# A change to a kernel

A Trainium2 kernel in Tile for eight cores. Each change is traced through the code before it is run; then its result is given, and at the end why.

## The inputs

From the reference program:

~~~python
kernel_name = 'mk_prb_d1_jaxref_r4_f7141c'
~~~

The reference program's inputs, by name, type and shape, before any split over the cores:

~~~text
L0_attn_input_tensor: bfloat16 [8, 512, 256]
L0_attn_ln_gamma: bfloat16 [256]
L0_attn_ln_beta: bfloat16 [256]
L0_attn_W_in: bfloat16 [256, 1160]
L0_attn_b_in: bfloat16 [1160]
L0_attn_A_log: bfloat16 [8]
L0_attn_D_skip: bfloat16 [8]
L0_attn_dt_bias: bfloat16 [8]
L0_attn_W_out: bfloat16 [512, 256]
L0_attn_b_out: bfloat16 [256]
L0_ffn_Wq: bfloat16 [256, 256]
L0_ffn_bq: bfloat16 [256]
L0_ffn_Wk: bfloat16 [256, 256]
L0_ffn_bk: bfloat16 [256]
L0_ffn_Wv: bfloat16 [256, 256]
L0_ffn_bv: bfloat16 [256]
L0_ffn_Wo: bfloat16 [256, 256]
L0_ffn_bo: bfloat16 [256]
L0_ffn_router_w: bfloat16 [256, 1]
L0_ffn_router_b: bfloat16 [1]
L0_ffn_W1: bfloat16 [4, 256, 1024]
L0_ffn_b1: bfloat16 [4, 1024]
L0_ffn_W2: bfloat16 [4, 1024, 256]
L0_ffn_b2: bfloat16 [4, 256]
L0_ffn_ln1_g: bfloat16 [256]
L0_ffn_ln1_b: bfloat16 [256]
L0_ffn_ln2_g: bfloat16 [256]
L0_ffn_ln2_b: bfloat16 [256]
~~~

## The kernel

This version passes the check below. Parts that the changes do not touch are left out, as marked.

~~~python
from concourse import bass, mybir
from concourse.bass import MemoryType
from concourse.libnrt import PhysicalAddress, physical_to_logical_core_id
from concourse.replica_groups import get_dma_mask_from_physical
BF = mybir.dt.bfloat16
F32 = mybir.dt.float32
F16 = mybir.dt.float16
I32 = mybir.dt.int32
ACT = mybir.ActivationFunctionType
OP = mybir.AluOpType
AX = mybir.AxisListType
EPS = 1e-5
def input_shard_spec():
    return {"L0_attn_input_tensor": (("core_a", "core_b", "hbm"), None, None)}
def bc(ap, dim, n):
    s = list(ap.shape)
    return ap.unsqueeze(dim).broadcast_to(s[:dim] + [n] + s[dim:])
def to_rank0(arm):
    rank = arm.logical % 8
    chip = arm.pa.phys - arm.pa.phys % 8
    (dst,) = [c for c in range(chip, chip + 8) if physical_to_logical_core_id(c, arm.node_id_4) == arm.logical - rank]
    pa = PhysicalAddress.from_phys(dst, node_id=arm.node_id_4)
    return rank, pa, (0xFFFF if rank == 0 else get_dma_mask_from_physical(arm.pa.phys, dst))
def kernel(tc, ins, outs):
    nc = tc.nc
    V, S, T, G = nc.vector, nc.scalar, nc.tensor, nc.gpsimd
    A = {k[8:]: v for k, v in ins.items() if k.startswith("L0_attn_")}
    F = {k[7:]: v for k, v in ins.items() if k.startswith("L0_ffn_")}
# ... lines 29 to 32 left out
    with es:
        cst = es.enter_context(tc.tile_pool(name="cst", bufs=1))
        sm = es.enter_context(tc.tile_pool(name="sm", bufs=2))
        hp = es.enter_context(tc.tile_pool(name="hp", bufs=2))
        es_m = contextlib.ExitStack()
        es_a = contextlib.ExitStack()
        pha = es_a.enter_context(tc.tile_pool(name="pha", bufs=1))
        wk = es_a.enter_context(tc.tile_pool(name="wk", bufs=2))
        def ct(shape, dt, name):
            return cst.tile(shape, dt, name=name, tag=name)
        def at(shape, dt, name):
            return pha.tile(shape, dt, name=name, tag=name)
        one_bf = ct([128, 128], BF, "one_bf")
        V.memset(one_bf[:], 1.0)
        ident = ct([128, 128], BF, "ident")
        G.affine_select(out=ident[:], in_=one_bf[:], pattern=[[-1, 128]], compare_op=OP.is_equal, fill=0.0, base=0, channel_multiplier=1)
        x_sb = ct([128, 4, 256], BF, "x_sb")
        def load_w(name, src, eng, kd, n):
            t = (at if name in ("win", "wq", "wkk", "wv", "wout") else ct)([128, kd, n], BF, name)
            eng.dma_start(out=t[:], in_=src.rearrange("(k p) n -> p k n", p=128))
            return t
        vr = ct([16, 128], BF, "vr")
        def row(r, src, n):
            nc.sync.dma_start(out=vr[r:r + n, :], in_=src.rearrange("(r c) -> r c", c=128))
        def bcast(name, src, n):
            t = ct([128, n], BF, name)
            nc.sync.dma_start(out=t[:], in_=bc(src, 0, 128))
            return t
        for tb in range(4):
            (nc.sync if tb % 2 == 0 else nc.scalar).dma_start(out=x_sb[:, tb, :], in_=x_in[0, tb * 128:(tb + 1) * 128, :])
        wq = load_w("wq", F["Wq"][:, :], nc.scalar, 2, 256)
        wkk = load_w("wkk", F["Wk"][:, :], nc.scalar, 2, 256)
        row(0, A["ln_gamma"][:], 2)
        row(2, A["ln_beta"][:], 2)
        row(6, F["bq"][:], 2)
        row(8, F["bk"][:], 2)
        row(10, F["bv"][:], 2)
        win = at([128, 2, 1160], BF, "win")
        nc.sync.dma_start(out=win[:, :, 1024:1160], in_=A["W_in"][:, 1024:1160].rearrange("(k p) n -> p k n", p=128))
        row(4, A["b_in"][1024:1152], 1)
        nc.sync.dma_start(out=vr[5:6, 0:64], in_=A["b_in"][1088:1152].unsqueeze(0))
        nc.sync.dma_start(out=vr[5:6, 64:128], in_=A["b_in"][1024:1088].unsqueeze(0))
        dtb_b = bcast("dtb_b", A["dt_bias"][:], 8)
        binc_b = bcast("binc_b", A["b_in"][1024:1160], 136)
        alog_b = bcast("alog_b", A["A_log"][:], 8)
        vr2 = ct([32, 128], BF, "vr2")
        wv = load_w("wv", F["Wv"][:, :], nc.sync, 2, 256)
        nc.sync.dma_start(out=win[:, :, 512:1024], in_=A["W_in"][:, 512:1024].rearrange("(k p) n -> p k n", p=128))
        dsk_b = bcast("dsk_b", A["D_skip"][:], 8)
        bin_b = bcast("bin_b", A["b_in"][512:1024], 512)
        brow = ct([128, 1024], BF, "brow")
        G.memset(brow[:], 0.0)
        nc.sync.dma_start(out=brow[0:1, 0:512], in_=A["b_in"][0:512].unsqueeze(0))
        nc.sync.dma_start(out=win[:, :, 0:512], in_=A["W_in"][:, 0:512].rearrange("(k p) n -> p k n", p=128))
        wo = load_w("wo", F["Wo"][:, :], nc.sync, 2, 256)
        wout = load_w("wout", A["W_out"][:, :], nc.sync, 4, 256)
        nc.sync.dma_start(out=brow[0:1, 512:768], in_=F["bo"][:].unsqueeze(0))
        nc.sync.dma_start(out=brow[0:1, 768:1024], in_=A["b_out"][:].unsqueeze(0))
        nc.sync.dma_start(out=brow[1:2, 768:1024], in_=F["ln2_b"][:].unsqueeze(0))
        g1_b = bcast("g1_b", F["ln1_g"][:], 256)
        b1l_b = bcast("b1l_b", F["ln1_b"][:], 256)
# ... lines 94 to 102 left out
        for e in range(4):
            nc.sync.dma_start(out=w1[:, e], in_=F["W1"][e].rearrange("(k p) n -> p k n", p=128))
            nc.sync.dma_start(out=w2[:, e], in_=F["W2"][e].rearrange("(k p) n -> p k n", p=128))
        S.preload_act_table_set("natural_log_exp_and_others")
        one_h = ct([128, 128], F16, "one_h")
        G.memset(one_h[:], 1.0)
        ident_h = ct([128, 128], F16, "ident_h")
        G.affine_select(out=ident_h[:], in_=one_h[:], pattern=[[-1, 128]], compare_op=OP.is_equal, fill=0.0, base=0, channel_multiplier=1)
        row0 = ct([128, 128], BF, "row0")
        G.affine_select(out=row0[:], in_=one_bf[:], pattern=[[0, 128]], compare_op=OP.is_ge, fill=0.0, base=0, channel_multiplier=-1)
        row1 = ct([128, 128], BF, "row1")
        G.affine_select(out=row1[:], in_=one_bf[:], pattern=[[0, 128]], compare_op=OP.is_ge, fill=0.0, base=1, channel_multiplier=-1)
        tri_bf = ct([128, 128], BF, "tri_bf")
        G.affine_select(out=tri_bf[:], in_=one_bf[:], pattern=[[1, 128]], compare_op=OP.is_ge, fill=0.0, base=0, channel_multiplier=-1)
        tri_h = ct([128, 128], F16, "tri_h")
        G.affine_select(out=tri_h[:], in_=one_h[:], pattern=[[1, 128]], compare_op=OP.is_ge, fill=0.0, base=0, channel_multiplier=-1)
        u_h = ct([128, 128], F16, "u_h")
        G.affine_select(out=u_h[:], in_=one_h[:], pattern=[[-1, 128]], compare_op=OP.is_gt, fill=0.0, base=0, channel_multiplier=1)
        hm = ct([128, 8], F32, "hm")
        V.memset(hm[:], 1.0)
        G.affine_select(out=hm[:], in_=hm[:], pattern=[[-16, 8]], compare_op=OP.is_ge, fill=0.0, base=0, channel_multiplier=1)
        G.affine_select(out=hm[:], in_=hm[:], pattern=[[16, 8]], compare_op=OP.is_ge, fill=0.0, base=15, channel_multiplier=-1)
        hmx = ct([128, 2], F32, "hmx")
        V.tensor_reduce(out=hmx[:], in_=hm[:].rearrange("p (i j) -> p j i", j=2), axis=AX.X, op=OP.add)
        nhalf = ct([128, 8], F32, "nhalf")
        V.memset(nhalf[:], -0.5)
        def ln_stats(src, name, n):
            st = ct([128, n, 6], F32, name + "st")
            mv = ct([128, n, 2], F32, name + "mv")
            for i in range(n):
                V.bn_stats(out=st[:, i, :], in_=src(i))
            for i in range(n):
                V.bn_aggr(out=mv[:, i, :], in_=st[:, i, :])
            return mv
        psA = es_a.enter_context(tc.tile_pool(name="psA", bufs=3, space=MemoryType.PSUM))
        psS = es_a.enter_context(tc.tile_pool(name="psS", bufs=2, space=MemoryType.PSUM))
        psO = es_a.enter_context(tc.tile_pool(name="psO", bufs=1, space=MemoryType.PSUM))
        def pA(dt=F32, n=512):
            return psA.tile([128, n], dt, name="pA", tag="pA")
        def warm(n):
            wm = pA()
            for i in range(n):
                T.matmul(wm[:, 0:128], lhsT=one_bf[:], rhs=one_bf[:], start=True, stop=True)
        warm(44)
        mv = ln_stats(lambda i: x_sb[:, i, :], "x", 4)
        rs = ct([128, 8], F32, "rs")
        ve = ct([128, 8], F32, "ve")
        V.tensor_scalar(out=ve[:, 0:4], in0=mv[:, :, 1], scalar1=EPS, scalar2=None, op0=OP.add)
        V.scalar_tensor_tensor(out=ve[:, 4:8], in0=ve[:, 0:4], scalar=EPS, in1=mv[:, :, 1], op0=OP.mult, op1=OP.add)
        S.activation(out=ve[:], in_=ve[:], func=ACT.Ln)
        S.activation(out=rs[:], in_=ve[:], func=ACT.Exp, scale=-0.5)
        xn = ct([128, 4, 256], F32, "xn")
        xnb = at([128, 4, 256], BF, "xnb")
        nmb = at([128, 4, 256], BF, "nmb")
        for i in range(4):
            V.tensor_scalar(out=xnb[:, i, :], in0=x_sb[:, i, :], scalar1=mv[:, i, 0:1], scalar2=rs[:, i:i + 1], op0=OP.subtract, op1=OP.mult)
        es_m.enter_context(tc.manual_schedule(engines={mybir.EngineType.PE, mybir.EngineType.Activation}))
        xT = at([128, 2, 512], BF, "xT")
        uT = at([128, 2, 512], BF, "uT")
        for kd in range(2):
            pt = pA(BF, 1024)
            for tb in range(4):
                T.transpose(pt[:, tb * 128:(tb + 1) * 128], xnb[:, tb, kd * 128:(kd + 1) * 128], ident[:])
            if kd == 0:
                S.copy(out=xT[:, kd, :], in_=pt[:, 0:512])
            else:
                V.tensor_copy(out=xT[:, kd, :], in_=pt[:, 0:512])
        vc = ct([128, 16], F32, "vc")
        pt = pA(BF, 1024)
        T.transpose(pt[:, 0:12], vr[0:12, :], ident[0:12, 0:12])
        V.tensor_copy(out=vc[:, 0:12], in_=pt[:, 0:12])
        b1c = ct([128, 32], F32, "b1c")
        def do_b1c():
            pt = pA(BF, 1024)
            T.transpose(pt[:, 0:32], vr2[:], ident[0:32, 0:32])
            V.tensor_copy(out=b1c[:], in_=pt[:, 0:32])
        bq4 = ct([128, 2], F32, "bq4")
        V.tensor_scalar(out=bq4[:], in0=vc[:, 6:8], scalar1=0.25, scalar2=None, op0=OP.mult)
        qT = at([128, 2, 512], BF, "qT")
        kz = at([128, 2, 2, 512], BF, "kz")
        kT = at([128, 2, 512], BF, "kT")
        vaug = at([128, 4, 16, 17], BF, "vaug")
        G.memset(vaug[:, :, :, 16:17], 1.0)
        def proj_fm(w, m):
            p = pA()
            for kd in range(2):
                T.matmul(p[:], lhsT=w[:, kd, m * 128:(m + 1) * 128], rhs=xT[:, kd, :], start=(kd == 0), stop=(kd == 1))
            return p
        def do_q(m):
            p = proj_fm(wq, m)
            S.activation(out=qT[:, m, :], in_=p[:], func=ACT.Identity, bias=bq4[:, m:m + 1], scale=0.25)
        def do_k(m):
            p = proj_fm(wkk, m)
            V.tensor_scalar(out=kT[:, m, :], in0=p[:], scalar1=vc[:, 8 + m:9 + m], scalar2=None, op0=OP.add)
            for j in range(2):
                V.tensor_scalar(out=kz[:, j, m, :], in0=kT[:, m, :], scalar1=hmx[:, j:j + 1], scalar2=None, op0=OP.mult)
        def do_v(kb):
            p = pA()
            for kd in range(2):
                T.matmul(p[:, 0:256], lhsT=xT[:, kd, kb * 128:(kb + 1) * 128], rhs=wv[:, kd, :], start=(kd == 0), stop=(kd == 1))
            src = p[:, 0:256].rearrange("p (h d) -> p h d", d=16)
            if kb % 2 == 0:
                S.copy(out=vaug[:, kb, :, 0:16], in_=src)
            else:
                V.tensor_copy(out=vaug[:, kb, :, 0:16], in_=src)
        for i in range(4):
            V.tensor_scalar(out=nmb[:, i, :], in0=x_sb[:, i, :], scalar1=mv[:, i, 0:1], scalar2=rs[:, 4 + i:5 + i], op0=OP.subtract, op1=OP.mult)
        def do_uT():
            for kd in range(2):
                pt = pA(BF, 1024)
                for tb in range(4):
                    T.transpose(pt[:, tb * 128:(tb + 1) * 128], nmb[:, tb, kd * 128:(kd + 1) * 128], ident[:])
                if kd == 0:
                    V.tensor_scalar(out=uT[:, kd, :], in0=pt[:, 0:512], scalar1=vc[:, kd:kd + 1], scalar2=vc[:, 2 + kd:3 + kd], op0=OP.mult, op1=OP.add)
                else:
                    S.activation(out=uT[:, kd, :], in_=pt[:, 0:512], func=ACT.Identity, scale=vc[:, kd:kd + 1], bias=vc[:, 2 + kd:3 + kd])
        for i in range(4):
            G.tensor_scalar(out=xn[:, i, :], in0=x_sb[:, i, :], scalar1=mv[:, i, 0:1], scalar2=rs[:, i:i + 1], op0=OP.subtract, op1=OP.mult)
        btm = at([128, 4, 128], BF, "btm")
        G.memset(btm[:, :, 64:128], 0.0)
        dtp = ct([128, 4, 8], F32, "dtp")
        dbias = ct([128, 8], F32, "dbias")
        V.tensor_tensor(out=dbias[:], in0=binc_b[:, 128:136], in1=dtb_b[:], op=OP.add)
        dI = at([128, 8, 128], BF, "dI")
        G.tensor_tensor(out=dI[:], in0=bc(ident[:], 1, 8), in1=bc(dsk_b[:], 2, 128), op=OP.mult)
        aneg = ct([128, 8], F32, "aneg")
# ... lines 229 to 234 left out
        dtt = ct([128, 4, 8], F32, "dtt")
        dec = ct([128, 3, 4, 8], F32, "dec")
        def do_dt():
            for tb in range(4):
                p = pA()
                for kd in range(2):
                    T.matmul(p[:, 0:136], lhsT=uT[:, kd, tb * 128:(tb + 1) * 128], rhs=win[:, kd, 1024:1160], start=(kd == 0), stop=(kd == 1))
                V.tensor_tensor(out=dtp[:, tb, :], in0=p[:, 128:136], in1=dbias[:], op=OP.add)
                V.tensor_tensor(out=btm[:, tb, 0:64], in0=p[:, 0:64], in1=binc_b[:, 0:64], op=OP.add)
            V.scalar_tensor_tensor(out=dab[:], in0=dtf, scalar=-1.0, in1=dtf, op0=OP.mult, op1=OP.min)
            S.activation(out=dab[:], in_=dab[:], func=ACT.Exp)
            S.activation(out=dab[:], in_=dab[:], func=ACT.Ln, bias=1.0)
            V.scalar_tensor_tensor(out=dtv[:].rearrange("p a b -> p (a b)"), in0=dtf, scalar=0.0, in1=dab[:], op0=OP.max, op1=OP.add)
            V.tensor_tensor(out=dtt[:], in0=dtv[:], in1=bc(aneg[:], 1, 4), op=OP.mult)
            V.tensor_scalar(out=dta[:], in0=dtt[:], scalar1=-1.0, scalar2=-60000.0, op0=OP.mult, op1=OP.max)
            V.tensor_scalar(out=ldt[:], in0=dtv[:], scalar1=1e-30, scalar2=None, op0=OP.max)
            S.activation(out=lnd[:], in_=ldt[:], func=ACT.Ln)
            S.preload_act_table_set("exp_and_others")
        def do_dec():
            pd = pA()
            dflat = dta[:].rearrange("p a b -> p (a b)")
            T.matmul(pd[:, 0:32], lhsT=tri_h[:], rhs=dflat, start=True, stop=True)
            T.matmul(pd[:, 32:64], lhsT=u_h[:], rhs=dflat, start=True, stop=True)
            T.matmul(pd[:, 64:96], lhsT=one_h[:], rhs=dflat, start=True, stop=True)
            S.activation(out=dec[:].rearrange("p a b c -> p (a b c)"), in_=pd[:, 0:96], func=ACT.Exp)
        attn = ct([128, 4, 256], BF, "attn")
# ... lines 261 to 265 left out
        l1 = ct([128, 4, 2], F32, "l1")
        rs1 = ct([128, 4], F32, "rs1")
        def ln1_t(tb, ps, on_act):
            pt = ps(BF, 1024)
            for kd in range(2):
                T.transpose(pt[:, kd * 128:(kd + 1) * 128], attn[:, tb, kd * 128:(kd + 1) * 128], ident[:])
            for kd in range(2):
                if on_act and kd:
                    S.activation(out=aT[:, kd, tb * 128:(tb + 1) * 128], in_=pt[:, kd * 128:(kd + 1) * 128], func=ACT.Identity, bias=vc[:, 10 + kd:11 + kd])
                else:
                    V.tensor_scalar(out=aT[:, kd, tb * 128:(tb + 1) * 128], in0=pt[:, kd * 128:(kd + 1) * 128], scalar1=vc[:, 10 + kd:11 + kd], scalar2=None, op0=OP.add)
        def ln1_w(tb, ps):
            p = ps()
            T.matmul(p[:, 0:256], lhsT=row0[:], rhs=brow[:, 512:768], start=True, stop=False)
            for kd in range(2):
                T.matmul(p[:, 0:256], lhsT=aT[:, kd, tb * 128:(tb + 1) * 128], rhs=wo[:, kd, :], start=False, stop=(kd == 1))
            V.tensor_tensor(out=x1[:, tb, :], in0=p[:, 0:256], in1=xn[:, tb, :], op=OP.add)
            st = sm.tile([128, 6], F32, name="st", tag="st")
            V.bn_stats(out=st[:], in_=x1[:, tb, :])
            V.bn_aggr(out=l1[:, tb, :], in_=st[:])
        def rstd(dst, mvs, n):
            v2 = sm.tile([128, 4], F32, name="v2", tag="v2")
            V.tensor_scalar(out=v2[:, 0:n], in0=mvs, scalar1=EPS, scalar2=None, op0=OP.add)
            G.tensor_tensor(out=dst, in0=v2[:, 0:n], in1=nhalf[:, 0:n], op=OP.pow)
        def ln1_n(tb, on_act):
            V.scalar_tensor_tensor(out=x1[:, tb, :], in0=x1[:, tb, :], scalar=l1[:, tb, 0:1], in1=g1_b[:], op0=OP.subtract, op1=OP.mult)
            V.scalar_tensor_tensor(out=x1[:, tb, :], in0=x1[:, tb, :], scalar=rs1[:, tb:tb + 1], in1=b1l_b[:], op0=OP.mult, op1=OP.add)
            x1b = sm.tile([128, 256], BF, name="x1b", tag="x1b")
            if on_act:
                S.copy(out=x1b[:], in_=x1[:, tb, :])
            else:
                G.tensor_copy(out=x1b[:], in_=x1[:, tb, :])
            return x1b
        def ln1_x(tb, ps, x1b, on_act):
            pt = ps(BF, 1024)
            for kd in range(2):
                T.transpose(pt[:, kd * 128:(kd + 1) * 128], x1b[:, kd * 128:(kd + 1) * 128], ident[:])
            dst = x1T[:, :, tb * 128:(tb + 1) * 128]
            src = pt[:, 0:256].rearrange("p (k t) -> p k t", k=2)
            if on_act:
                S.copy(out=dst, in_=src)
            else:
                V.tensor_copy(out=dst, in_=src)
            kj = sm.tile([128, 256], F32, name="kj", tag="kj")
            V.scalar_tensor_tensor(out=kj[:], in0=x1[:, tb, :], scalar=1.0, in1=rw_b[:], op0=OP.mult, op1=OP.mult, accum_out=keys[:, tb:tb + 1])
        def router(half):
            hs = slice(half * 2, half * 2 + 2)
            kk = sm.tile([128, 2], F32, name="kk", tag="kk")
            V.tensor_scalar(out=kk[:], in0=keys[:, hs], scalar1=rb_b[:, 0:1], scalar2=None, op0=OP.add)
            ki = sm.tile([128, 2], I32, name="ki", tag="ki")
            kf = sm.tile([128, 2], F32, name="kf", tag="kf")
            gt = sm.tile([128, 2], F32, name="gt", tag="gt")
            V.tensor_copy(out=ki[:], in_=kk[:])
            V.tensor_copy(out=kf[:], in_=ki[:])
            V.tensor_tensor(out=gt[:], in0=kf[:], in1=kk[:], op=OP.is_gt)
            V.tensor_tensor(out=ki[:], in0=kf[:], in1=gt[:], op=OP.subtract)
            V.tensor_scalar(out=ki[:], in0=ki[:], scalar1=3, scalar2=None, op0=OP.bitwise_and)
            V.tensor_copy(out=kf[:], in_=ki[:])
            for e in range(4):
                V.tensor_scalar(out=msk[:, e, hs], in0=kf[:], scalar1=float(e), scalar2=None, op0=OP.is_equal)
        fill = []
        wcb = at([128, 2, 128], BF, "wcb")
        G.tensor_copy(out=wcb[:, :, 0:64], in_=win[:, :, 1088:1152])
        G.tensor_copy(out=wcb[:, :, 64:128], in_=win[:, :, 1024:1088])
        bT = at([128, 512], BF, "bT")
        cT = at([128, 512], BF, "cT")
        G.memset(bT[64:128, :], 0.0)
        def do_bc():
            p = pA()
            for kd in range(2):
                T.matmul(p[:], lhsT=win[:, kd, 1024:1152], rhs=uT[:, kd, :], start=(kd == 0), stop=(kd == 1))
            V.tensor_scalar(out=bT[0:64, :], in0=p[0:64, :], scalar1=vc[0:64, 4:5], scalar2=None, op0=OP.add)
            p = pA()
            for kd in range(2):
                T.matmul(p[:], lhsT=wcb[:, kd, :], rhs=uT[:, kd, :], start=(kd == 0), stop=(kd == 1))
            V.tensor_scalar(out=cT[:], in0=p[:], scalar1=vc[:, 5:6], scalar2=None, op0=OP.add)
        xs = at([128, 4, 512], BF, "xs")
        sz = at([128, 4, 512], BF, "sz")
        dtxe = at([128, 4, 512], BF, "dtxe")
        ded = ct([128, 4, 8], F32, "ded")
        def hv(ap):
            return ap.rearrange("p (h d) -> p h d", d=64)
        def do_xs(tb):
            if tb == 0:
                V.tensor_tensor(out=ded[:], in0=dec[:, 1], in1=dtv[:], op=OP.mult)
            p = pA()
            for kd in range(2):
                T.matmul(p[:], lhsT=uT[:, kd, tb * 128:(tb + 1) * 128], rhs=win[:, kd, 512:1024], start=(kd == 0), stop=(kd == 1))
            V.tensor_tensor(out=xs[:, tb, :], in0=p[:], in1=bin_b[:], op=OP.add)
            G.tensor_tensor(out=hv(dtxe[:, tb, :]), in0=hv(xs[:, tb, :]), in1=bc(ded[:, tb, :], 2, 64), op=OP.mult)
        def do_z(tb):
            p = pA()
            T.matmul(p[:], lhsT=row0[:], rhs=brow[:, 0:512], start=True, stop=False)
            for kd in range(2):
                T.matmul(p[:], lhsT=uT[:, kd, tb * 128:(tb + 1) * 128], rhs=win[:, kd, 0:512], start=False, stop=(kd == 1))
            th = wk.tile([128, 512], BF, name="th", tag="th")
            S.activation(out=th[:], in_=p[:], func=ACT.Tanh, scale=0.5)
            V.scalar_tensor_tensor(out=sz[:, tb, :], in0=th[:], scalar=1.0, in1=p[:], op0=OP.add, op1=OP.mult)
# ... lines 364 to 366 left out
        def do_dr(c):
            drs[c] = wk.tile([128, 8, 128], F16, name="dr", tag="dr")
            G.tensor_tensor(out=drs[c][:], in0=bc(tri_h[:], 1, 8), in1=bc(dta[:, c, :], 2, 128), op=OP.mult)
# ... lines 370 to 372 left out
        ys = {}
        def do_gm(c):
            cs = slice(c * 128, (c + 1) * 128)
            pg = pA()
            T.matmul(pg[:, 0:128], lhsT=bT[:, cs], rhs=cT[:, cs], start=True, stop=True)
            gms[c] = wk.tile([128, 128], BF, name="gm", tag="gm")
            V.tensor_tensor(out=gms[c][:], in0=pg[:, 0:128], in1=tri_bf[:], op=OP.mult)
        def do_L(c, hh):
            if hh == 0:
                Ls[c] = wk.tile([128, 8, 128], BF, name="L", tag="L")
                Ms[c] = wk.tile([128, 8, 128], BF, name="M", tag="M")
            L, M = Ls[c], Ms[c]
            pl = pA()
            T.matmul(pl[:], lhsT=u_h[:], rhs=drs[c][:, hh * 4:hh * 4 + 4, :].rearrange("p a b -> p (a b)"), start=True, stop=False)
            T.matmul(pl[:].rearrange("p (a b) -> p a b", a=4), lhsT=ident_h[:], rhs=bc(lnd[:, c, hh * 4:hh * 4 + 4], 2, 128), start=False, stop=True)
            S.activation(out=L[:, hh * 4:hh * 4 + 4, :].rearrange("p a b -> p (a b)"), in_=pl[:], func=ACT.Exp)
            V.tensor_tensor(out=M[:, hh * 4:hh * 4 + 4, :], in0=L[:, hh * 4:hh * 4 + 4, :], in1=bc(gms[c][:], 1, 4), op=OP.mult)
        yis = {}
        def do_yi(c):
            pi = pA()
            T.matmul(pi[:], lhsT=cT[:, c * 128:(c + 1) * 128], rhs=ss["bf"][:], start=True, stop=True)
            yis[c] = wk.tile([128, 512], BF, name="yi", tag="yi")
            V.tensor_tensor(out=hv(yis[c][:]), in0=hv(pi[:]), in1=bc(dec[:, 0, c, :], 2, 64), op=OP.mult)
        def do_y(c):
            py = pA()
            for h in range(8):
                hs = slice(h * 64, (h + 1) * 64)
                T.matmul(py[:, hs], lhsT=Ms[c][:, h, :], rhs=xs[:, c, hs], start=True, stop=False)
                T.matmul(py[:, hs], lhsT=dI[:, h, :], rhs=xs[:, c, hs], start=False, stop=True)
            y = ys[c] = wk.tile([128, 512], BF, name="y", tag="y")
            if c == 0:
                V.tensor_tensor(out=y[:], in0=py[:], in1=sz[:, c, :], op=OP.mult)
            else:
                V.tensor_tensor(out=y[:], in0=py[:], in1=yis[c][:], op=OP.add)
                V.tensor_tensor(out=y[:], in0=y[:], in1=sz[:, c, :], op=OP.mult)
        def do_yT(c):
            pt = pA(BF, 1024)
            for j in range(4):
                T.transpose(pt[:, j * 128:(j + 1) * 128], ys[c][:, j * 128:(j + 1) * 128], ident[:])
            S.mul(out=yT[:, :, c * 128:(c + 1) * 128], in_=pt[:, 0:512].rearrange("p (j t) -> p j t", j=4), mul=0.5)
        def do_state(c):
            ps = pA()
            T.matmul(ps[:], lhsT=btm[:, c, :], rhs=dtxe[:, c, :], start=True, stop=True)
            nf = wk.tile([128, 512], F32, name="st_f", tag="st_f")
            nb = wk.tile([128, 512], BF, name="st_bf", tag="st_bf")
            if ss["f"] is None:
                V.tensor_copy(out=nf[:], in_=ps[:])
            else:
                tmp = wk.tile([128, 512], F32, name="sttmp", tag="sttmp")
                G.tensor_tensor(out=hv(tmp[:]), in0=hv(ss["f"][:]), in1=bc(dec[:, 2, c, :], 2, 64), op=OP.mult)
                V.tensor_tensor(out=nf[:], in0=tmp[:], in1=ps[:], op=OP.add)
            G.tensor_copy(out=nb[:], in_=nf[:])
            ss["f"], ss["bf"] = nf, nb
        base = ct([128, 4, 256], F32, "base")
        xx = at([128, 4, 256], F32, "xx")
        def do_xx(i):
            G.tensor_tensor(out=xx[:, i, :], in0=x_sb[:, i, :], in1=xn[:, i, :], op=OP.add)
        def do_base(tb):
            p = pA()
            T.matmul(p[:, 0:256], lhsT=row1[:], rhs=brow[:, 768:1024], start=True, stop=False)
            for j in range(4):
                T.matmul(p[:, 0:256], lhsT=yT[:, j, tb * 128:(tb + 1) * 128], rhs=wout[:, j, :], start=False, stop=(j == 3))
            do_xx(tb)
            V.tensor_tensor(out=base[:, tb, :], in0=p[:, 0:256], in1=xx[:, tb, :], op=OP.add)
        o_sb = ct([128, 4, 16], F32, "o_rz")
        ptp = es_a.enter_context(tc.tile_pool(name="ptp", bufs=6))
# ... lines 439 to 441 left out
        bint = ct([1, 1], I32, "bint")
        def check_z(half):
            z = o_sb[:, half * 2:half * 2 + 2, :].rearrange("p a b -> p (a b)")
            V.tensor_reduce(out=lim[:, half, 0:1], in_=z, axis=AX.X, op=OP.max)
            V.tensor_reduce(out=lim[:, half, 1:2], in_=z, axis=AX.X, op=OP.min)
            V.tensor_scalar(out=bad[:, half:half + 1], in0=lim[:, half, 1:2], scalar1=1e-30, scalar2=None, op0=OP.is_lt)
            V.scalar_tensor_tensor(out=badb[:, half:half + 1], in0=lim[:, half, 0:1], scalar=1e20, in1=bad[:, half:half + 1], op0=OP.is_gt, op1=OP.add)
        def flag():
            pz = pA()
            for half in range(2):
                T.matmul(pz[0:1, 0:1], lhsT=one_bf[:, 0:1], rhs=badb[:, half:half + 1], start=(half == 0), stop=(half == 1))
            V.tensor_copy(out=bint[:], in_=pz[0:1, 0:1])
        def do_scores(half, m, j, kp):
            sc = [psS.tile([128, 2, 2, 256], F32, name="sc", tag="sc") for _ in range(2)]
# ... lines 456 to 461 left out
            for a in range(2):
                pt = ptp.tile([128, 2, 2, 256], BF, name="pt", tag="pt")
# ... lines 464 to 467 left out
        def do_pv(half, m, j, pts):
            if j == 0:
                os_[0] = psO.tile([128, 2, 8, 17], F32, name="o", tag="o")
            o = os_[0]
            for i in range(4):
                h8 = 2 * i + j
                for q in range(2):
                    for kb in range(4):
                        T.matmul(o[:, q, h8, :], lhsT=pts[kb // 2][i // 2][:, i % 2, kb % 2, q * 128:(q + 1) * 128], rhs=vaug[:, kb, m * 8 + h8, :], start=(kb == 0), stop=(kb == 3))
            if j == 1:
                qs = slice(half * 2, half * 2 + 2)
                rz = o_sb[:, qs, m * 8:m * 8 + 8]
                V.reciprocal(out=rz, in_=o[:, :, :, 16])
                V.tensor_tensor(out=attn[:, qs, m * 128:(m + 1) * 128].rearrange("p q (h d) -> p q h d", d=16), in0=o[:, :, :, 0:16], in1=bc(rz, 3, 16), op=OP.mult)
                if m == 1:
                    check_z(half)
        def relu(out, p, col, on_act):
            if on_act:
                S.activation(out=out, in_=p, func=ACT.Relu, bias=col)
            else:
                V.tensor_scalar(out=out, in0=p, scalar1=col, scalar2=0.0, op0=OP.add, op1=OP.max)
        def ffn0(e):
            box = {}
            def up(f2, late=False):
                if f2 == 0:
                    box["h"] = hp.tile([128, 8, 256], BF, name="hT", tag="hT")
                hT = box["h"]
                p = pA()
                for i in range(2):
                    f = f2 * 2 + i
                    for kd in range(2):
                        T.matmul(p[:, i * 256:(i + 1) * 256], lhsT=w1[:, e, kd, f * 128:(f + 1) * 128], rhs=x1T[:, kd, 0:256], start=(kd == 0), stop=(kd == 1))
                for i in range(2):
                    f = f2 * 2 + i
                    relu(hT[:, f, :], p[:, i * 256:(i + 1) * 256], b1c[:, e * 8 + f:e * 8 + f + 1], late or f % 3 == 0)
            def down(q):
                hT = box["h"]
                p = pA()
                T.matmul(p[:, 0:256], lhsT=row0[:], rhs=b2r[:, e * 256:(e + 1) * 256], start=True, stop=False)
                for f in range(8):
                    T.matmul(p[:, 0:256], lhsT=hT[:, f, q * 128:(q + 1) * 128], rhs=w2[:, e, f, :], start=False, stop=(f == 7))
                V.scalar_tensor_tensor(out=x1[:, q, :], in0=p[:, 0:256], scalar=msk[:, e, q:q + 1], in1=x1[:, q, :], op0=OP.mult, op1=OP.add)
            return [lambda late=False: up(0, late), lambda late=False: up(1, late), lambda late=False: up(2, late), lambda late=False: up(3, late), lambda: down(0), lambda: down(1)]
        def ln1(half, ps, on_act):
            a = half * 2
            box = []
            return [
                lambda: (ln1_t(a, ps, on_act), ln1_t(a + 1, ps, on_act)),
                lambda: (ln1_w(a, ps), ln1_w(a + 1, ps), rstd(rs1[:, a:a + 2], l1[:, a:a + 2, 1], 2)),
                lambda: box.extend((ln1_n(a, on_act), ln1_n(a + 1, on_act))),
                lambda: (ln1_x(a, ps, box[0], on_act), ln1_x(a + 1, ps, box[1], on_act)),
                lambda: router(half),
            ]
        def pF(dt=F32, n=1024):
            return psS.tile([128, 2 * n if dt == BF else 1024], dt, name="sc", tag="sc")
        def safe_softmax():
            rv = nc.values_load(bint[0:1, 0:1], min_val=0, max_val=256)
            kh = at([128, 1024], BF, "kh")
            pf = at([128, 1024], BF, "pf")
            nm = at([128, 1], F32, "nm")
            rz = at([128, 1], F32, "rz")
            hx = at([128, 8, 256], BF, "hx")
            with tc.If(rv > 0, preferred_fallthrough_block=False):
                with tc.For_i(0, 2, 1) as m:
                    with tc.For_i(0, 8, 1) as h8:
                        hd = h8 + m * 8
                        V.tensor_scalar(out=kh[:, 0:512], in0=kT[:, bass.ds(m, 1), :].rearrange("p a b -> p (a b)"), scalar1=hm[:, bass.ds(h8, 1)], scalar2=None, op0=OP.mult)
                        for qb in range(4):
                            sc = pF()
                            T.matmul(sc[:, 0:512], lhsT=qT[:, bass.ds(m, 1), qb * 128:qb * 128 + 128].rearrange("p a b -> p (a b)"), rhs=kh[:, 0:512], start=True, stop=True)
                            V.tensor_reduce(out=nm[:], in_=sc[:, 0:512], axis=AX.X, op=OP.max, negate=True)
                            S.activation(out=pf[:, 0:512], in_=sc[:, 0:512], func=ACT.Exp, bias=nm[:, 0:1])
                            tp = pF(BF)
                            for kb in range(4):
                                T.transpose(tp[:, kb * 128:(kb + 1) * 128], pf[:, kb * 128:(kb + 1) * 128], ident[:])
                            V.tensor_copy(out=pf[:, 512:1024], in_=tp[:, 0:512])
                            o = pF()
                            for kb in range(4):
                                T.matmul(o[:, 0:17], lhsT=pf[:, 512 + kb * 128:512 + (kb + 1) * 128], rhs=vaug[:, kb, bass.ds(hd, 1), :].rearrange("p a b -> p (a b)"), start=(kb == 0), stop=(kb == 3))
                            V.reciprocal(out=rz[:], in_=o[:, 16:17])
                            V.tensor_scalar(out=attn[:, qb, bass.ds(hd * 16, 16)], in0=o[:, 0:16], scalar1=rz[:, 0:1], scalar2=None, op0=OP.mult)
                for f in ln1(0, pF, False) + ln1(1, pF, False):
                    f()
                with tc.For_i(0, 4, 1) as e:
                    for f in range(8):
                        p = pF()
                        for kd in range(2):
                            T.matmul(p[:, 0:256], lhsT=w1[:, bass.ds(e, 1), kd, f * 128:(f + 1) * 128].rearrange("p a b -> p (a b)"), rhs=x1T[:, kd, 0:256], start=(kd == 0), stop=(kd == 1))
                        V.tensor_scalar(out=hx[:, f, :], in0=p[:, 0:256], scalar1=b1c[:, bass.ds(e * 8 + f, 1)], scalar2=0.0, op0=OP.add, op1=OP.max)
                    for q in range(2):
                        p = pF()
                        T.matmul(p[:, 0:256], lhsT=row0[:], rhs=b2r[:, bass.ds(e * 256, 256)], start=True, stop=False)
                        for f in range(8):
                            T.matmul(p[:, 0:256], lhsT=hx[:, f, q * 128:(q + 1) * 128], rhs=w2[:, bass.ds(e, 1), f, :].rearrange("p a b -> p (a b)"), start=False, stop=(f == 7))
                        V.scalar_tensor_tensor(out=x1[:, q, :], in0=p[:, 0:256], scalar=msk[:, bass.ds(e, 1), q:q + 1].rearrange("p a b -> p (a b)"), in1=x1[:, q, :], op0=OP.mult, op1=OP.add)
        ff = [ffn0(e) for e in range(4)]
        def P(fn, *a):
            return lambda: fn(*a)
        def L2(c):
            return lambda: (do_L(c, 0), do_L(c, 1), do_dr(c + 1) if c < 3 else None)
        def xg(c):
            return lambda: (do_xs(c), do_gm(c))
        la = ln1(0, pA, False)
        plan = [
            [do_dt, P(do_v, 0), P(do_v, 1), P(do_v, 2), P(do_v, 3), P(warm, 4)],
            [do_dec, P(do_dr, 0), do_bc, xg(0), P(do_q, 1), P(do_k, 1)],
            [P(do_z, 0), L2(0), xg(1)],
            [P(do_y, 0), P(do_state, 0), L2(1)],
            [P(do_z, 1), P(do_yT, 0), P(do_yi, 1), xg(2)],
            [P(do_y, 1), P(do_state, 1), L2(2), P(do_base, 0)],
            [P(do_z, 2), P(do_yT, 1), P(do_yi, 2), xg(3)],
            [P(do_y, 2), P(do_state, 2), L2(3), P(do_base, 1)],
            [P(do_z, 3), P(do_yT, 2), P(do_yi, 3), la[0]],
            [la[1], P(do_y, 3), P(do_base, 2), la[2]],
            [P(do_yT, 3), do_b1c, la[3], la[4], ff[0][0], ff[0][1]],
            [P(do_base, 3), ff[0][2], ff[0][3], ff[1][0]],
            [ff[0][4], ff[1][1], ff[1][2], ff[1][3]],
            [ff[0][5], ff[2][0], ff[2][1]],
            [ff[1][4], ff[2][2], ff[2][3]],
            [ff[1][5], ff[3][0], ff[3][1]],
        ]
        warm(8)
        do_q(0)
        do_k(0)
        do_uT()
        warm(10)
        S.activation(out=aneg[:], in_=alog_b[:], func=ACT.Exp)
        steps = [(half, m, j, kp) for half in range(2) for m in range(2) for j in range(2) for kp in range(2)]
        prev = None
        cur = []
        for s, (half, m, j, kp) in enumerate(steps):
            cur.append(do_scores(half, m, j, kp))
            if prev is not None:
                do_pv(*prev)
                prev = None
            if kp == 1:
                prev = (half, m, j, cur)
                cur = []
            for f in plan[s]:
                f()
        do_pv(*prev)
        lb = ln1(1, pA, True)
        def late(f):
            return lambda: f(True)
        for f in [late(ff[3][2]), lb[0], ff[2][4], lb[1], late(ff[3][3]), ff[2][5], lb[2], ff[3][4], flag, lb[3], lb[4], ff[3][5]]:
            f()
        es_m.close()
        safe_softmax()
        es_a.close()
        psW = es.enter_context(tc.tile_pool(name="psW", bufs=3, space=MemoryType.PSUM))
        psB = es.enter_context(tc.tile_pool(name="psB", bufs=4, space=MemoryType.PSUM))
        def pB(dt=F32, n=512):
            return psB.tile([128, n], dt, name="pB", tag="pB")
# ... lines 621 to 623 left out
        def ffn1(tb, e):
            ts = slice(tb * 128, tb * 128 + 128)
            box = []
            def up():
                hT = hp.tile([128, 8, 256], BF, name="hT", tag="hT")
                box.append(hT)
                for f4 in range(2):
                    p = pB()
                    for i in range(4):
                        f = f4 * 4 + i
                        for kd in range(2):
                            T.matmul(p[:, i * 128:(i + 1) * 128], lhsT=w1[:, e, kd, f * 128:(f + 1) * 128], rhs=x1T[:, kd, ts], start=(kd == 0), stop=(kd == 1))
                    for i in range(4):
                        f = f4 * 4 + i
                        relu(hT[:, f, 0:128], p[:, i * 128:(i + 1) * 128], b1c[:, e * 8 + f:e * 8 + f + 1], f % 2 == 0)
            def down():
                hT = box[0]
                p = psW.tile([128, 256], F32, name="pW", tag="pW")
                T.matmul(p[:], lhsT=row0[:], rhs=b2r[:, e * 256:(e + 1) * 256], start=True, stop=False)
                for f in range(8):
                    T.matmul(p[:], lhsT=hT[:, f, 0:128], rhs=w2[:, e, f, :], start=False, stop=(f == 7))
                V.scalar_tensor_tensor(out=x1[:, tb, :], in0=p[:], scalar=msk[:, e, tb:tb + 1], in1=x1[:, tb, :], op0=OP.mult, op1=OP.add)
            return up, down
        every = ct([128, 4, 8, 256], BF, "every")
        cc = es.enter_context(tc.collective(replica_groups=[list(range(8))], shared_outs=[every[:]], sems=4))
        def ln2(tb):
            st = sm.tile([128, 6], F32, name="st", tag="st")
            V.bn_stats(out=st[:], in_=x1[:, tb, :])
            V.bn_aggr(out=l2[:, tb, :], in_=st[:])
            rstd(rs2[:, tb:tb + 1], l2[:, tb, 1:2], 1)
            V.scalar_tensor_tensor(out=x1[:, tb, :], in0=x1[:, tb, :], scalar=l2[:, tb, 0:1], in1=g2_b[:], op0=OP.subtract, op1=OP.mult)
            V.scalar_tensor_tensor(out=mine[:, tb, :], in0=x1[:, tb, :], scalar=rs2[:, tb:tb + 1], in1=base[:, tb, :], op0=OP.mult, op1=OP.add)
            for arm in tc.SwitchCoreId([mybir.EngineType.Pool]):
                rank, pa, mask = to_rank0(arm)
                cc.remote_dma(every[:, tb, rank, :], mine[:, tb, :], remote_sem=cc.sems[tb], pid=pa.pnc, routing_id=pa.rid, dma_engine_mask=mask)
            with tc.If(pid == 0):
                cc.wait_inc(cc.sems[tb], 96, acquire=[every[:, tb]])
                nc.sync.dma_start(out=outs[0][:, tb * 128:(tb + 1) * 128, :].rearrange("r p d -> p r d"), in_=every[:, tb])
        units = [(tb, *ffn1(tb, e)) for tb in (2, 3) for e in range(4)]
        units[0][1]()
        for n, (tb, up, down) in enumerate(units):
            if n + 1 < len(units):
# ... lines 666 to 674 left out
~~~

## The check

Each version is built for the chip and then run in the instruction-level simulator with its race detector on. The run must end, and the outputs must be finite and agree with the reference within bounds. A version can fail by a data race, a semaphore race, a deadlock, NaN or inf, wrong values, a read of memory that it has not written, or a refusal by the build. The simulator fills memory that was never written with NaN and refuses most reads of bytes that still belong to an earlier tile. Tile gives a tile its slot at its first write; tiles of one tag take their slots in the order in which the code first writes them, while other ready work may be reordered; a deadlock over slots is found when the kernel is built.

## Change 1, to the kernel above

~~~diff
--- before.py
+++ after.py
@@ -46,6 +46,14 @@
         V.memset(one_bf[:], 1.0)
         ident = ct([128, 128], BF, "ident")
         G.affine_select(out=ident[:], in_=one_bf[:], pattern=[[-1, 128]], compare_op=OP.is_equal, fill=0.0, base=0, channel_multiplier=1)
+        hm = ct([128, 8], F32, "hm")
+        V.memset(hm[:], 1.0)
+        G.affine_select(out=hm[:], in_=hm[:], pattern=[[-16, 8]], compare_op=OP.is_ge, fill=0.0, base=0, channel_multiplier=1)
+        G.affine_select(out=hm[:], in_=hm[:], pattern=[[16, 8]], compare_op=OP.is_ge, fill=0.0, base=15, channel_multiplier=-1)
+        hmx = ct([128, 2], F32, "hmx")
+        V.tensor_reduce(out=hmx[:], in_=hm[:].rearrange("p (i j) -> p j i", j=2), axis=AX.X, op=OP.add)
+        nhalf = ct([128, 8], F32, "nhalf")
+        V.memset(nhalf[:], -0.5)
         x_sb = ct([128, 4, 256], BF, "x_sb")
         def load_w(name, src, eng, kd, n):
             t = (at if name in ("win", "wq", "wkk", "wv", "wout") else ct)([128, kd, n], BF, name)
@@ -67,11 +75,11 @@
         row(6, F["bq"][:], 2)
         row(8, F["bk"][:], 2)
         row(10, F["bv"][:], 2)
-        win = at([128, 2, 1160], BF, "win")
-        nc.sync.dma_start(out=win[:, :, 1024:1160], in_=A["W_in"][:, 1024:1160].rearrange("(k p) n -> p k n", p=128))
         row(4, A["b_in"][1024:1152], 1)
         nc.sync.dma_start(out=vr[5:6, 0:64], in_=A["b_in"][1088:1152].unsqueeze(0))
         nc.sync.dma_start(out=vr[5:6, 64:128], in_=A["b_in"][1024:1088].unsqueeze(0))
+        win = at([128, 2, 1160], BF, "win")
+        nc.sync.dma_start(out=win[:, :, 1024:1160], in_=A["W_in"][:, 1024:1160].rearrange("(k p) n -> p k n", p=128))
         dtb_b = bcast("dtb_b", A["dt_bias"][:], 8)
         binc_b = bcast("binc_b", A["b_in"][1024:1160], 136)
         alog_b = bcast("alog_b", A["A_log"][:], 8)
@@ -118,14 +126,6 @@
         G.affine_select(out=tri_h[:], in_=one_h[:], pattern=[[1, 128]], compare_op=OP.is_ge, fill=0.0, base=0, channel_multiplier=-1)
         u_h = ct([128, 128], F16, "u_h")
         G.affine_select(out=u_h[:], in_=one_h[:], pattern=[[-1, 128]], compare_op=OP.is_gt, fill=0.0, base=0, channel_multiplier=1)
-        hm = ct([128, 8], F32, "hm")
-        V.memset(hm[:], 1.0)
-        G.affine_select(out=hm[:], in_=hm[:], pattern=[[-16, 8]], compare_op=OP.is_ge, fill=0.0, base=0, channel_multiplier=1)
-        G.affine_select(out=hm[:], in_=hm[:], pattern=[[16, 8]], compare_op=OP.is_ge, fill=0.0, base=15, channel_multiplier=-1)
-        hmx = ct([128, 2], F32, "hmx")
-        V.tensor_reduce(out=hmx[:], in_=hm[:].rearrange("p (i j) -> p j i", j=2), axis=AX.X, op=OP.add)
-        nhalf = ct([128, 8], F32, "nhalf")
-        V.memset(nhalf[:], -0.5)
         def ln_stats(src, name, n):
             st = ct([128, n, 6], F32, name + "st")
             mv = ct([128, n, 2], F32, name + "mv")
@@ -156,7 +156,11 @@
         nmb = at([128, 4, 256], BF, "nmb")
         for i in range(4):
             V.tensor_scalar(out=xnb[:, i, :], in0=x_sb[:, i, :], scalar1=mv[:, i, 0:1], scalar2=rs[:, i:i + 1], op0=OP.subtract, op1=OP.mult)
-        es_m.enter_context(tc.manual_schedule(engines={mybir.EngineType.PE, mybir.EngineType.Activation}))
+        man = {mybir.EngineType.PE, mybir.EngineType.Activation}
+        es_m.enter_context(tc.manual_schedule(engines=man | {mybir.EngineType.DVE}))
+        def do_nmb(i):
+            V.tensor_scalar(out=nmb[:, i, :], in0=x_sb[:, i, :], scalar1=mv[:, i, 0:1], scalar2=rs[:, 4 + i:5 + i], op0=OP.subtract, op1=OP.mult)
+        do_nmb(0)
         xT = at([128, 2, 512], BF, "xT")
         uT = at([128, 2, 512], BF, "uT")
         for kd in range(2):
@@ -167,6 +171,8 @@
                 S.copy(out=xT[:, kd, :], in_=pt[:, 0:512])
             else:
                 V.tensor_copy(out=xT[:, kd, :], in_=pt[:, 0:512])
+        for i in range(1, 4):
+            do_nmb(i)
         vc = ct([128, 16], F32, "vc")
         pt = pA(BF, 1024)
         T.transpose(pt[:, 0:12], vr[0:12, :], ident[0:12, 0:12])
@@ -180,7 +186,9 @@
         V.tensor_scalar(out=bq4[:], in0=vc[:, 6:8], scalar1=0.25, scalar2=None, op0=OP.mult)
         qT = at([128, 2, 512], BF, "qT")
         kz = at([128, 2, 2, 512], BF, "kz")
-        kT = at([128, 2, 512], BF, "kT")
+        bkm = ct([128, 2, 2], F32, "bkm")
+        for j in range(2):
+            V.tensor_scalar(out=bkm[:, j, :], in0=vc[:, 8:10], scalar1=hmx[:, j:j + 1], scalar2=None, op0=OP.mult)
         vaug = at([128, 4, 16, 17], BF, "vaug")
         G.memset(vaug[:, :, :, 16:17], 1.0)
         def proj_fm(w, m):
@@ -193,9 +201,8 @@
             S.activation(out=qT[:, m, :], in_=p[:], func=ACT.Identity, bias=bq4[:, m:m + 1], scale=0.25)
         def do_k(m):
             p = proj_fm(wkk, m)
-            V.tensor_scalar(out=kT[:, m, :], in0=p[:], scalar1=vc[:, 8 + m:9 + m], scalar2=None, op0=OP.add)
             for j in range(2):
-                V.tensor_scalar(out=kz[:, j, m, :], in0=kT[:, m, :], scalar1=hmx[:, j:j + 1], scalar2=None, op0=OP.mult)
+                V.tensor_scalar(out=kz[:, j, m, :], in0=p[:], scalar1=hmx[:, j:j + 1], scalar2=bkm[:, j, m:m + 1], op0=OP.mult, op1=OP.add)
         def do_v(kb):
             p = pA()
             for kd in range(2):
@@ -205,8 +212,6 @@
                 S.copy(out=vaug[:, kb, :, 0:16], in_=src)
             else:
                 V.tensor_copy(out=vaug[:, kb, :, 0:16], in_=src)
-        for i in range(4):
-            V.tensor_scalar(out=nmb[:, i, :], in0=x_sb[:, i, :], scalar1=mv[:, i, 0:1], scalar2=rs[:, 4 + i:5 + i], op0=OP.subtract, op1=OP.mult)
         def do_uT():
             for kd in range(2):
                 pt = pA(BF, 1024)
@@ -222,7 +227,6 @@
         G.memset(btm[:, :, 64:128], 0.0)
         dtp = ct([128, 4, 8], F32, "dtp")
         dbias = ct([128, 8], F32, "dbias")
-        V.tensor_tensor(out=dbias[:], in0=binc_b[:, 128:136], in1=dtb_b[:], op=OP.add)
         dI = at([128, 8, 128], BF, "dI")
         G.tensor_tensor(out=dI[:], in0=bc(ident[:], 1, 8), in1=bc(dsk_b[:], 2, 128), op=OP.mult)
         aneg = ct([128, 8], F32, "aneg")
@@ -235,6 +239,7 @@
         dtt = ct([128, 4, 8], F32, "dtt")
         dec = ct([128, 3, 4, 8], F32, "dec")
         def do_dt():
+            V.tensor_tensor(out=dbias[:], in0=binc_b[:, 128:136], in1=dtb_b[:], op=OP.add)
             for tb in range(4):
                 p = pA()
                 for kd in range(2):
@@ -244,6 +249,7 @@
             V.scalar_tensor_tensor(out=dab[:], in0=dtf, scalar=-1.0, in1=dtf, op0=OP.mult, op1=OP.min)
             S.activation(out=dab[:], in_=dab[:], func=ACT.Exp)
             S.activation(out=dab[:], in_=dab[:], func=ACT.Ln, bias=1.0)
+        def do_dt2():
             V.scalar_tensor_tensor(out=dtv[:].rearrange("p a b -> p (a b)"), in0=dtf, scalar=0.0, in1=dab[:], op0=OP.max, op1=OP.add)
             V.tensor_tensor(out=dtt[:], in0=dtv[:], in1=bc(aneg[:], 1, 4), op=OP.mult)
             V.tensor_scalar(out=dta[:], in0=dtt[:], scalar1=-1.0, scalar2=-60000.0, op0=OP.mult, op1=OP.max)
@@ -404,7 +410,9 @@
                 V.tensor_tensor(out=y[:], in0=py[:], in1=sz[:, c, :], op=OP.mult)
             else:
                 V.tensor_tensor(out=y[:], in0=py[:], in1=yis[c][:], op=OP.add)
-                V.tensor_tensor(out=y[:], in0=y[:], in1=sz[:, c, :], op=OP.mult)
+        def do_zy(c):
+            do_z(c)
+            V.tensor_tensor(out=ys[c][:], in0=ys[c][:], in1=sz[:, c, :], op=OP.mult)
         def do_yT(c):
             pt = pA(BF, 1024)
             for j in range(4):
@@ -479,7 +487,7 @@
                 rz = o_sb[:, qs, m * 8:m * 8 + 8]
                 V.reciprocal(out=rz, in_=o[:, :, :, 16])
                 V.tensor_tensor(out=attn[:, qs, m * 128:(m + 1) * 128].rearrange("p q (h d) -> p q h d", d=16), in0=o[:, :, :, 0:16], in1=bc(rz, 3, 16), op=OP.mult)
-                if m == 1:
+                if m == 1 and half == 0:
                     check_z(half)
         def relu(out, p, col, on_act):
             if on_act:
@@ -508,16 +516,17 @@
                     T.matmul(p[:, 0:256], lhsT=hT[:, f, q * 128:(q + 1) * 128], rhs=w2[:, e, f, :], start=False, stop=(f == 7))
                 V.scalar_tensor_tensor(out=x1[:, q, :], in0=p[:, 0:256], scalar=msk[:, e, q:q + 1], in1=x1[:, q, :], op0=OP.mult, op1=OP.add)
             return [lambda late=False: up(0, late), lambda late=False: up(1, late), lambda late=False: up(2, late), lambda late=False: up(3, late), lambda: down(0), lambda: down(1)]
-        def ln1(half, ps, on_act):
-            a = half * 2
+        def ln1_blk(tb, ps, on_act):
             box = []
             return [
-                lambda: (ln1_t(a, ps, on_act), ln1_t(a + 1, ps, on_act)),
-                lambda: (ln1_w(a, ps), ln1_w(a + 1, ps), rstd(rs1[:, a:a + 2], l1[:, a:a + 2, 1], 2)),
-                lambda: box.extend((ln1_n(a, on_act), ln1_n(a + 1, on_act))),
-                lambda: (ln1_x(a, ps, box[0], on_act), ln1_x(a + 1, ps, box[1], on_act)),
-                lambda: router(half),
+                lambda: ln1_t(tb, ps, on_act),
+                lambda: (ln1_w(tb, ps), rstd(rs1[:, tb:tb + 1], l1[:, tb:tb + 1, 1], 1)),
+                lambda: box.append(ln1_n(tb, on_act)),
+                lambda: ln1_x(tb, ps, box[0], on_act),
             ]
+        def ln1(half, ps, on_act):
+            blk = [ln1_blk(half * 2 + q, ps, on_act) for q in range(2)]
+            return [lambda i=i: (blk[0][i](), blk[1][i]()) for i in range(4)] + [lambda: router(half)]
         def pF(dt=F32, n=1024):
             return psS.tile([128, 2 * n if dt == BF else 1024], dt, name="sc", tag="sc")
         def safe_softmax():
@@ -531,7 +540,8 @@
                 with tc.For_i(0, 2, 1) as m:
                     with tc.For_i(0, 8, 1) as h8:
                         hd = h8 + m * 8
-                        V.tensor_scalar(out=kh[:, 0:512], in0=kT[:, bass.ds(m, 1), :].rearrange("p a b -> p (a b)"), scalar1=hm[:, bass.ds(h8, 1)], scalar2=None, op0=OP.mult)
+                        V.tensor_tensor(out=kh[:, 512:1024], in0=kz[:, 0, bass.ds(m, 1), :].rearrange("p a b -> p (a b)"), in1=kz[:, 1, bass.ds(m, 1), :].rearrange("p a b -> p (a b)"), op=OP.add)
+                        V.tensor_scalar(out=kh[:, 0:512], in0=kh[:, 512:1024], scalar1=hm[:, bass.ds(h8, 1)], scalar2=None, op0=OP.mult)
                         for qb in range(4):
                             sc = pF()
                             T.matmul(sc[:, 0:512], lhsT=qT[:, bass.ds(m, 1), qb * 128:qb * 128 + 128].rearrange("p a b -> p (a b)"), rhs=kh[:, 0:512], start=True, stop=True)
@@ -569,20 +579,20 @@
             return lambda: (do_xs(c), do_gm(c))
         la = ln1(0, pA, False)
         plan = [
-            [do_dt, P(do_v, 0), P(do_v, 1), P(do_v, 2), P(do_v, 3), P(warm, 4)],
-            [do_dec, P(do_dr, 0), do_bc, xg(0), P(do_q, 1), P(do_k, 1)],
-            [P(do_z, 0), L2(0), xg(1)],
-            [P(do_y, 0), P(do_state, 0), L2(1)],
-            [P(do_z, 1), P(do_yT, 0), P(do_yi, 1), xg(2)],
-            [P(do_y, 1), P(do_state, 1), L2(2), P(do_base, 0)],
-            [P(do_z, 2), P(do_yT, 1), P(do_yi, 2), xg(3)],
-            [P(do_y, 2), P(do_state, 2), L2(3), P(do_base, 1)],
-            [P(do_z, 3), P(do_yT, 2), P(do_yi, 3), la[0]],
-            [la[1], P(do_y, 3), P(do_base, 2), la[2]],
-            [P(do_yT, 3), do_b1c, la[3], la[4], ff[0][0], ff[0][1]],
-            [P(do_base, 3), ff[0][2], ff[0][3], ff[1][0]],
-            [ff[0][4], ff[1][1], ff[1][2], ff[1][3]],
-            [ff[0][5], ff[2][0], ff[2][1]],
+            [do_dt],
+            [do_dt2, do_dec, P(do_dr, 0), P(do_v, 0), P(do_v, 1), P(do_v, 2), P(do_v, 3), do_bc, xg(0), P(warm, 4)],
+            [P(do_q, 1), P(do_k, 1), L2(0), P(do_z, 0)],
+            [P(do_y, 0), P(do_state, 0), xg(1), L2(1)],
+            [P(do_yi, 1), P(do_y, 1), P(do_state, 1), P(do_yT, 0), P(do_zy, 1)],
+            [xg(2), P(do_base, 0), L2(2)],
+            [P(do_yi, 2), P(do_y, 2), P(do_state, 2), P(do_yT, 1), P(do_zy, 2)],
+            [xg(3), P(do_base, 1), L2(3)],
+            [P(do_yi, 3), la[0], P(do_yT, 2), P(warm, 6)],
+            [la[1], P(do_y, 3), P(do_base, 2), P(do_zy, 3)],
+            [la[2], do_b1c, P(warm, 12), la[3], la[4], ff[0][0]],
+            [ff[0][1], P(do_yT, 3), ff[0][2], ff[0][3], ff[1][0]],
+            [ff[0][4], P(do_base, 3), ff[1][1], ff[1][2]],
+            [ff[0][5], ff[1][3], ff[2][0], ff[2][1]],
             [ff[1][4], ff[2][2], ff[2][3]],
             [ff[1][5], ff[3][0], ff[3][1]],
         ]
@@ -592,6 +602,8 @@
         do_uT()
         warm(10)
         S.activation(out=aneg[:], in_=alog_b[:], func=ACT.Exp)
+        es_m.close()
+        es_m.enter_context(tc.manual_schedule(engines=man))
         steps = [(half, m, j, kp) for half in range(2) for m in range(2) for j in range(2) for kp in range(2)]
         prev = None
         cur = []
@@ -606,10 +618,10 @@
             for f in plan[s]:
                 f()
         do_pv(*prev)
-        lb = ln1(1, pA, True)
+        b2, b3 = ln1_blk(2, pA, True), ln1_blk(3, pA, True)
         def late(f):
             return lambda: f(True)
-        for f in [late(ff[3][2]), lb[0], ff[2][4], lb[1], late(ff[3][3]), ff[2][5], lb[2], ff[3][4], flag, lb[3], lb[4], ff[3][5]]:
+        for f in [late(ff[3][2]), b2[0], b3[0], late(ff[3][3]), b2[1], b3[1], P(check_z, 1), ff[2][4], b2[2], b3[2], flag, ff[2][5], b2[3], ff[3][4], b3[3], ff[3][5], P(warm, 8)]:
             f()
         es_m.close()
         safe_softmax()
@@ -659,6 +671,7 @@
             with tc.If(pid == 0):
                 cc.wait_inc(cc.sems[tb], 96, acquire=[every[:, tb]])
                 nc.sync.dma_start(out=outs[0][:, tb * 128:(tb + 1) * 128, :].rearrange("r p d -> p r d"), in_=every[:, tb])
+        router(1)
         units = [(tb, *ffn1(tb, e)) for tb in (2, 3) for e in range(4)]
         units[0][1]()
         for n, (tb, up, down) in enumerate(units):
~~~

### Trace

1. The hunks, in order.
 - `hm`, `hmx` and `nhalf` are built before `x_sb` instead of after `u_h`.
 - `win` and its first DMA move below the `vr` rows 4 and 5.
 - The manual schedule first includes DVE; `do_nmb` is emitted inside it, 0 first and then 1 to 3.
 - `kT` [128,2,512] goes and `bkm` [128,2,2] F32 arrives; `do_k` writes `kz` straight from PSUM.
 - `dbias` is computed inside `do_dt`; the tail of `do_dt` becomes `do_dt2`.
 - `do_y` drops the `sz` product for c > 0; `do_zy` does it.
 - `check_z(1)` leaves `do_pv`; `ln1` is split into `ln1_blk`.
 - `safe_softmax` rebuilds the keys in `kh[:, 512:1024]`.
 - `plan` is reordered; the manual schedule is closed and reopened without DVE; the tail list is new; `router(1)` moves after `es_a.close()`.

2. The early masks. `V.memset(hm[:], 1.0)`, two `G.affine_select` calls and `V.tensor_reduce(out=hmx[:]...)` need nothing but `hm`. `ct` is defined above them, and `nhalf` depends on nothing. Each name is defined once after the move, so no tag in the bufs=1 pool is doubled. `win` is first read by `G.tensor_copy(out=wcb...)` and by `do_dt`, both below its new place.

3. DVE in a manual section: can code order on three engines close a cycle? DVE order is `do_nmb(0)`, the `xT` kd=1 copy, nmb 1 to 3, the `vc` copy, `bq4`, two `bkm`, two `kz`, and the kd=0 half of `do_uT`. Each waits for something emitted earlier: `xnb` transposes, `vr` DMAs, `vc`, `hmx`, the projection, `nmb`. PE and Activation are also in code order. For pA with three slots, the pA tiles are xT 0, xT 1, vr, warm(8), q(0), k(0), uT 0, uT 1, warm(10). Every reader of a tile is written before the third tile after it, and `warm` tiles have no reader. All waits point backwards in the text. The omitted lines near `aneg` are not judged. `es_m.close()` followed by `enter_context` on the same ExitStack is legal Python.

4. `do_k`. Old: (p + bias) rounded, then times mask. New: `in0=p[:], scalar1=hmx[:, j:j + 1], scalar2=bkm[:, j, m:m + 1]` with mult then add, giving p·mask + bias·mask. `bkm[:, j, :]` is `vc[:, 8:10]` times `hmx` column j, so `bkm[:, j, m]` carries the bias of block m. One PSUM tensor and two F32 [P,1] scalars are legal; the Trainium skill's vector page asks only that two pointer scalars share a dtype. Masks are 0 or 1, so `kz` takes the same rounding. `vr` rows 0 to 11 are all written (0-1, 2-3, 4, 5, 6-7, 8-9, 10-11), so `vc[:, 8:10]` is defined.

5. Is `kT` still read? The only printed reader was in `safe_softmax`, now `kz[:, 0, ...] + kz[:, 1, ...]`. The two head-parity masks are disjoint and cover all 128 partitions, so the sum restores the key exactly. `kh` is [128,1024]; the second half was idle. The multiply reads columns 512 to 1023 and writes 0 to 511, without overlap. Both inputs start at partition 0. `do_scores` is partly left out; nothing printed shows it reading `kT`.

6. First trips of `plan`. s=0: `do_dt` writes `btm`, `dtp`, `dab`, with `dbias` written first. s=1: `do_dt2` gives `dtv`, `dta`, `lnd`, then `do_dec`, `do_dr(0)`, the four `do_v`, `do_bc`, `xg(0)`. Does `do_pv` outrun `do_v`? `prev` is set at s=1 and first consumed at s=2, before `plan[2]` but after `plan[1]`, where `vaug` was filled. `do_q(1)` and `do_k(1)` run in `plan[2]`; m=1 scores begin at s=4. `aneg` is issued before the loop.

7. Scan chain.
 - s=2: `L2(0)` uses `gms[0]` and `drs[0]`, then makes `drs[1]`; `do_z(0)`.
 - s=3: `do_y(0)` reads `Ms[0]`, `xs` 0 and `sz` 0; state 0; `xg(1)` precedes `L2(1)`, whose `drs[2]` takes the slot of `drs[0]`, already read.
 - s=4: `do_yi(1)` reads state 0; `do_y(1)` reads `yis[1]`, `Ms[1]`; then `do_yT(0)` and `do_zy(1)`.
 - s=5: `xg(2)`, `do_base(0)`, `L2(2)`; M slot 0 was released by `do_y(0)`.
 - s=6: `do_y(2)` takes the `y` slot of `ys[0]`, whose last reader `do_yT(0)` came in s=4. `do_yT(1)` follows `do_zy(1)`.
 - s=7: `do_base(1)`; `L2(3)` reuses the slots of chunk 1, read at s=4.
 - s=8: `do_yT(2)` follows `do_zy(2)`.
 - s=9: `do_y(3)` takes the slot of `ys[1]`, read at s=6. `do_zy(3)` precedes `do_yT(3)` in s=11 and `do_base(3)` in s=12.
 
 `st_f`/`st_bf` for state 2 reuse state 0, last read at s=4 by the `sttmp` product and `do_yi(1)`. `do_state` therefore never waits forward.

8. Splitting the product: for c > 0 the old code also wrote `y` in BF after the add and multiplied in place. `do_zy` repeats the same instruction later, so values agree. For c=0 `sz` 0 exists by s=2.

9. LayerNorm and FFN. `la[0]` in `plan[8]` follows the `do_pv` at s=8 that completes half 0 of `attn`. `la[1]` s=9; `la[2]`, `do_b1c`, `la[3]`, `la[4]` and `ff[0][0]` in s=10, in that order. `rstd` with n=1 sees `l1[:, tb:tb + 1, 1]`, [128,1], matching `v2[:, 0:1]`, `nhalf[:, 0:1]` and `rs1[:, tb:tb + 1]`. The lambda binds `i=i`, and each block has its own `box`.
 `hT` has two slots: `ff[2][0]` in s=13 follows `ff[0][5]` in the same list; `ff[3][0]` in s=15 follows `ff[1][5]`. `ff[1][3]` in s=13 precedes `ff[1][4]` in s=14. In the tail, `ff[3][2]` and `ff[3][3]` precede `ff[3][4]`, and `ff[2][4]`, `ff[2][5]` follow their ups.

10. Tail slots: `x1b` has two buffers, written by `b2[2]` and `b3[2]` and read by `b2[3]` and `b3[3]`; no third is asked for between. In `sm` the `st` and `v2` tiles are consumed where they are made, and `kj` is a tile that nobody reads. `check_z(1)` precedes `flag`, and both `o_sb` halves are full after the last `do_pv`. The closing `warm(8)` writes a pA tile that nobody reads; the same helper's earlier tiles behave alike.

11. `router(1)` after `es_a.close()`. Question: do `keys`, `msk` and `rb_b` outlive `pha`? `sm` and `l1`/`rs1` are in pools that stay open, and `msk` is read by `ffn1`, so it must survive. The definition of `keys` is in lines left out; the printed neighbours `attn`, `l1` and `rs1` are all `ct`. If it were in `pha`, the read would be of a tile whose pool is closed; this stays an open point, not a finding. `msk` for tb 2 and 3 is first read in `ffn1.down`, after `router(1)`. If the guarded branch ran, `ln1(1)` rewrote `keys` and the router simply repeats. `b2` and `b3` write `keys` columns 2 and 3 before the branch.

12. Weighing. Every reordered producer precedes its consumer in text, slot reuse points backwards, and arithmetic is unchanged. The riskiest new access is the late read of `keys` in `router(1)`; `ln1_x` with `accum_out=keys[:, tb:tb + 1]` writes it in time, while its pool is not printed. Next is DVE under the manual schedule, closed by its backward-only waits. The forecast is a pass.

Verdict before the run: it passes the check (chance of passing: 81 in 100).

### Result

The version passed the check.

## Why change 1 passed

A near version read memory that it had not written, or went out of bounds:

~~~text
concourse.bass_interp.WorkerFailure: Worker process crashed during simulation: 1 (exit code 1), 2 (exit code 1), 3 (exit code 1), 4 (exit code 1), 5 (exit code 1), 6 (exit code 1), 7 (exit code 1), 8 (exit code 1)
Worker 1 raised RuntimeError: Attempt to read data for sbuf tensor sz_353 (id: 81) accessed memory that's uninitialized
(The other workers' errors are in this exception's `raised`, and on stderr.)
~~~

From that version to this one:

~~~diff
--- before.py
+++ after.py
@@ -411,5 +411,7 @@
             else:
                 V.tensor_tensor(out=y[:], in0=py[:], in1=yis[c][:], op=OP.add)
-                V.tensor_tensor(out=y[:], in0=y[:], in1=sz[:, c, :], op=OP.mult)
+        def do_zy(c):
+            do_z(c)
+            V.tensor_tensor(out=ys[c][:], in0=ys[c][:], in1=sz[:, c, :], op=OP.mult)
         def do_yT(c):
             pt = pA(BF, 1024)
@@ -582,10 +584,10 @@
             [P(do_q, 1), P(do_k, 1), L2(0), P(do_z, 0)],
             [P(do_y, 0), P(do_state, 0), xg(1), L2(1)],
-            [P(do_yi, 1), P(do_y, 1), P(do_state, 1), P(do_yT, 0), P(do_z, 1)],
+            [P(do_yi, 1), P(do_y, 1), P(do_state, 1), P(do_yT, 0), P(do_zy, 1)],
             [xg(2), P(do_base, 0), L2(2)],
-            [P(do_yi, 2), P(do_y, 2), P(do_state, 2), P(do_yT, 1), P(do_z, 2)],
+            [P(do_yi, 2), P(do_y, 2), P(do_state, 2), P(do_yT, 1), P(do_zy, 2)],
             [xg(3), P(do_base, 1), L2(3)],
             [P(do_yi, 3), la[0], P(do_yT, 2), P(warm, 6)],
-            [la[1], P(do_y, 3), P(do_base, 2), P(do_z, 3)],
+            [la[1], P(do_y, 3), P(do_base, 2), P(do_zy, 3)],
             [la[2], do_b1c, P(warm, 12), la[3], la[4], ff[0][0]],
             [ff[0][1], P(do_yT, 3), ff[0][2], ff[0][3], ff[1][0]],
~~~

The easiest break was the gate product. The new `plan` runs `P(do_y, 1)` ahead of the step that computes z for chunk 1, and chunks 2 and 3 do the same. In the near version `do_y` still held `V.tensor_tensor(out=y[:], in0=y[:], in1=sz[:, c, :], op=OP.mult)`, while `P(do_z, 1)` came last in that list. The read of `sz` was thus traced before its only write, so nothing made it wait for that write. The simulator refused it: `sbuf tensor sz_353` "accessed memory that's uninitialized". The message names the tensor and not the reader; `do_y(1)` at step 4 is the likely one, the first such read in code order.

Here the product sits in `do_zy`, directly after `do_z(c)`, and the three entries call `do_zy`. Every later reader follows: `do_yT(1)` at step 6 after `do_zy(1)` at 4, `do_yT(2)` at 8 after 6, `do_yT(3)` at 11 after 9. Chunk 0 keeps its product in `do_y` because `P(do_z, 0)` runs at step 2 and `P(do_y, 0)` at step 3. In the kernel before the change, `P(do_z, 1)` preceded `P(do_y, 1)` likewise.

The rule, that for most reads the slice of a tile that is read must be written in code order before its reader, follows from the code, and the message confirms it for `sz`.

On a chip. No chip run of this version is shown, and a pass in the simulator leaves that open.

The trace in hindsight. The forecast was right. Step 7 decided it with step 8: it placed each `do_zy` before its `do_yT`, and step 8 showed the moved product to be the same instruction. One sentence is false, without effect on the verdict: step 5 calls `safe_softmax` the only printed reader of `kT`, but the old `do_k` also read it, in `in0=kT[:, m, :]`, to write `kz`; the change removes both reads. Step 12 put the late read of `keys` first; the near run shows that the gate order was the place where a version did break. Step 11 left the pool of `keys` open because its definition is left out, and step 5 rested on unseen lines of `do_scores`. The pass settles in the simulator that `router(1)` reads live bytes and that no unseen line needs `kT`. Whether the run took the guarded branch of `safe_softmax` is not shown.

To carry over. When a plan list is reordered so that a consumer runs ahead of the step that fills one of its operands, check each operand that the consumer reads and confirm that the read moved behind the write, chunk by chunk, including the chunk that keeps the old form.
